# A change to a kernel

A Trainium2 kernel in raw Bass. Each change is traced through the code before it is run; then its result is given, and at the end why.

## The inputs

From the reference program:

~~~python
kernel_name = 'mk_conv_preact_d1_conv_nchw64_bc1bca'
_drawn_inputs = setup_inputs
def setup_inputs(seed: int = 0):
    np.random.seed(seed)
    _w = jnp.asarray
    def _rec_inputs():
        import jax
        import jax.numpy as jnp
        _gk = jax.random.key(seed)
        x = -7.109e-05 + 0.9999 * jax.random.normal(jax.random.fold_in(_gk, 1), (16, 64, 256, 256), jnp.float32)
        return x
    x = _rec_inputs()
    def _L0_conv_setup():
        import jax, jax.numpy as jnp
        import numpy as np
        EPS = 1e-08
        QMAX = 127.0
        def _act_quant(x):
            xc = jnp.clip(x, -8.0, 8.0)
            s = jnp.maximum(jnp.max(jnp.abs(jax.lax.stop_gradient(xc))), EPS) / QMAX
            x_int = jnp.clip(jnp.round(xc / s), -QMAX, QMAX)
            return xc + jax.lax.stop_gradient(x_int * s - xc)
        def _weight_quant(w):
            s = jnp.maximum(jnp.mean(jnp.abs(w), axis=(1, 2, 3), keepdims=True), EPS)
            w_q = jnp.clip(jnp.round(w / s), -1.0, 1.0)
            return w + jax.lax.stop_gradient(w_q * s - w)
        key = jax.random.key(seed)
        k1, k2 = jax.random.split(key)
        x = jax.random.normal(k1, (16, 64, 256, 256), dtype=jnp.float32)
        w = jax.random.normal(k2, (64, 64, 1, 1), dtype=jnp.float32) * np.sqrt(2.0 / 64.0)
        return {'x': x, 'weight': w}
    _L0_conv_all = _L0_conv_setup()
    _L0_conv_in = {k: v for k, v in _L0_conv_all.items() if k in ('weight', )}
    del _L0_conv_all
    return {
        "x": x,
        "L0_conv_weight": _L0_conv_in["weight"],
    }
def setup_inputs(seed=0):
    import zlib
    import numpy as np
    out = dict(_drawn_inputs(seed))
    spreads = {}
    factors = {}
    for name, (base, spread) in spreads.items():
        noise = np.random.default_rng([zlib.crc32(name.encode()), seed]).standard_normal(out[name].shape)
        drawn = base * np.exp(spread * noise) if base else spread * noise
        out[name] = jnp.asarray(drawn.astype(out[name].dtype))
    for name, factor in factors.items():
        out[name] = (out[name] * factor).astype(out[name].dtype)
    return out
~~~

## The kernel

This version passes the check below. Lines that stand in the diff are not repeated here, as marked.

~~~python
from contextlib import ExitStack
import concourse.bass as bass
from concourse import mybir
ALU = mybir.AluOpType
ACT = mybir.ActivationFunctionType
AX_X = mybir.AxisListType.X
F32 = mybir.dt.float32
BF16 = mybir.dt.bfloat16
P = 128
COLS = 4096
HALF = COLS // 2
KEPT = 4
RING1 = 7
# ... lines 14 to 55 stand in the diff
            return ctx.enter_context(nc.sbuf_tensor(name, shape, dt))
        def sem(name):
            return ctx.enter_context(nc.semaphore(name))
        ring = sb("ring", [P, SLOTS, COLS])
        halves = ring[:, :, :].rearrange("p s (h f) -> p (s h) f", h=2)
        levels = sb("levels", [P, 2, HALF])
        ints = sb("ints", [P, 2, HALF], BF16)
        kept_squares = levels[:, 0, :]
        act_junk = [ints[:, 0, b * 1024:(b + 1) * 1024] for b in range(2)]
        dve_junk = [ints[:, 1, b * SUM_DVE:(b + 1) * SUM_DVE] for b in range(2)]
# ... lines 66 to 79 stand in the diff
        row_stats = sb("row_stats", [P, 2, TILES])
        act_affine = sb("act_affine", [P, 2, TILES])
        tile_affine = sb("tile_affine", [P, 2, 2, 1])
        out_scale = sb("out_scale", [P, 1])
# ... lines 84 to 90 stand in the diff
        def small(cols):
# ... lines 92 to 130 stand in the diff
        part_made = sem("part_made")
        mean_made = sem("mean_made")
        mean_kept = sem("mean_kept")
        squared = sem("squared")
        maxed = sem("maxed")
        var_made = sem("var_made")
        var_kept = sem("var_kept")
# ... lines 138 to 143 stand in the diff
        quant_ready = sem("quant_ready")
        vec_step = sem("vec_step")
        loaded = [sem(f"loaded{s}") for s in range(SLOTS)]
        tile_affine_set = sem("tile_affine_set")
        scaled = sem("scaled")
        round_done = sem("round_done")
        clip_done = sem("clip_done")
        multiplied = sem("multiplied")
        combined = sem("combined")
        kept_stored = [sem(f"kept_stored{c}") for c in range(KEPT)]
        stored = [sem(f"stored{s}") for s in range(SLOTS)]
        def slot1(i):
            return (i + SHIFT) % RING1
# ... lines 157 to 263 stand in the diff
            act.wait_ge(var_kept, 1)
            nc.scalar.activation(std, var_eps, ACT.Sqrt).then_inc(std_guess, 1)
            act.wait_ge(peak_spread, 1)
            nc.scalar.activation(amax[:, 0:1], peak_ps, ACT.Sqrt).then_inc(amax_guess, 1)
            act.wait_ge(quant_ready, 1)
            def store(t, c):
                s = slot2(t, c)
                done = kept_stored[c] if isinstance(t, int) and t == 0 and c < KEPT else stored[s]
                act.wait_ge(combined, t * (2 * TC) + 2 * (c + 1))
# ... lines 273 to 280 stand in the diff
                    s = slot2(t, c)
                    if isinstance(t, int) and t == 0 and c < KEPT:
                        act.wait_ge(kept_loaded[c], 16)
                    else:
                        act.wait_ge(loaded[s], 16 * uses2(t, c))
                    for h in range(2):
                        if not (isinstance(t, int) and t == 0 and c == 0):
                            act.wait_ge(round_done, t * (2 * TC) + (2 * c + h - 1))
                        nc.scalar.activation(levels[:, h, :], halves[:, 2 * s + h, :], ACT.Identity,
                                             bias=tile_affine[:, a, 1, :],
# ... lines 291 to 300 stand in the diff
        def _(dve):
            steps = [0]
            def then(instruction):
# ... lines 304 to 386 stand in the diff
            half_rstd = group_stats[:, 1, :]
            dve.wait_ge(std_guess, 1)
            then(nc.vector.reciprocal(work[:, 0, :], std))
# ... lines 390 to 409 stand in the diff
            then(nc.vector.tensor_tensor(amax[:, 3:4], amax[:, 2:3], amax[:, 0:1], ALU.add))
            then(nc.vector.reciprocal(amax[:, 4:5], amax[:, 3:4]))
            then(nc.vector.tensor_scalar(amax[:, 5:6], amax[:, 4:5], 4.0 * QMAX, None, ALU.mult))
            then(nc.vector.tensor_scalar(act_affine[:, 0, :], row_stats[:, 1, :], amax[:, 5:6], None, ALU.mult))
            then(nc.vector.tensor_tensor(act_affine[:, 1, :], act_affine[:, 0, :], row_stats[:, 0, :], ALU.mult))
            nc.vector.tensor_scalar(out_scale[:, :], amax[:, 3:4], 0.5 / QMAX, w_small[:, 1:2],
                                    ALU.mult, ALU.mult).then_inc(quant_ready, 1)
            dve.wait_ge(quant_ready, 1)
            def quantise(h, u):
                dve.wait_ge(scaled, u + 1)
                nc.vector.tensor_scalar(ints[:, h, :], levels[:, h, :], ROUND, -ROUND,
                                        ALU.add, ALU.add).then_inc(round_done, 1)
                dve.wait_ge(round_done, u + 1)
                nc.vector.tensor_scalar(ints[:, h, :], ints[:, h, :], QMAX, -QMAX,
                                        ALU.min, ALU.max).then_inc(clip_done, 1)
            def combine(s, h, u):
                dve.wait_ge(multiplied, u + 1)
                part = halves[:, 2 * s + h, :]
                nc.vector.scalar_tensor_tensor(part, product[:, h, :], out_scale[:, :], part,
                                               ALU.mult, ALU.add).then_inc(combined, 1)
            quantise(0, 0)
            def row_tile(t, last=False):
                for c in range(TC):
                    for h in range(2):
                        u = t * (2 * TC) + (2 * c + h)
                        if not (last and c + 1 == TC and h == 1):
# ... lines 436 to 484 stand in the diff
            pe.wait_ge(quant_ready, 1)
            def row_tile(t):
                for c in range(TC):
                    for h in range(2):
                        u = t * (2 * TC) + (2 * c + h)
                        pe.wait_ge(clip_done, u + 1)
                        if not (isinstance(t, int) and t == 0 and c == 0):
                            pe.wait_ge(combined, u - 1)
                        for n in range(HALF // BANK):
                            mm = pe.matmul(product[:, h, n * BANK:(n + 1) * BANK], w_lhsT[:, :],
                                           ints[:, h, n * BANK:(n + 1) * BANK], start=True, stop=True)
                        mm.then_inc(multiplied, 1)
            row_tile(0)
            with pe.Fori(1, TILES) as t:
                row_tile(t)
_INS = ['x', 'L0_conv_weight']
_OUTS = [((16, 64, 256, 256), 'float32')]
def kernel(**inputs):
    import numpy as _np
    import concourse.bacc as _bacc
    from concourse import mybir as _mybir
    from concourse.bass_utils import run_bass_kernel_spmd as _run
    nc = _bacc.Bacc("TRN2", target_bir_lowering=False, num_devices=1)
    arrays, args = {}, []
    for name in _INS:
        a = _np.ascontiguousarray(inputs[name])
        arrays[f"in_{name}_dram"] = a
        args.append(nc.dram_tensor(f"in_{name}_dram", a.shape, _mybir.dt.from_np(a.dtype), kind="ExternalInput").ap())
    for i, (shape, dtype) in enumerate(_OUTS):
        dt = _mybir.dt.from_np(_np.dtype(dtype))
        args.append(nc.dram_tensor(f"out_{i}_dram", shape, dt, kind="ExternalOutput").ap())
    preact_quant_conv_kernel(nc, *args)
    r = _run(nc, [arrays], core_ids=[0])
    return r.results[0]["out_0_dram"]
~~~

## The check

Each version is built for the chip and then run in the instruction-level simulator with its race detector on. The run must end, and the outputs must be finite and agree with the reference within bounds. A version can fail by a data race, a semaphore race, a deadlock, NaN or inf, wrong values, a read of memory that it has not written, or a refusal by the build. The simulator fills memory that was never written with NaN and refuses most reads of bytes that still belong to an earlier tile.

## Change 1, to the kernel above

~~~diff
--- before.py
+++ after.py
@@ -14,42 +14,43 @@
 RING2 = 8
 SLOTS = RING1 + KEPT
 TURN = 2 * RING1
+PRE = 8
 BANK = 512
-R = 8
 GROUPS_NORM = 32
 GN_EPS = 1e-5
 QUANT_EPS = 1e-8
 QMAX = 127.0
 CLIP = 8.0
 ROUND = 1.5 * 2**23
+SUM_PE = 5 * BANK
 SUM_DVE = BANK
+SUM_ACT = COLS - SUM_PE - SUM_DVE
 def preact_quant_conv_kernel(nc: bass.Bass, x: bass.AP, weight: bass.AP, out: bass.AP):
     B, C, H, W = x.shape
     PIX = H * W
     CO = weight.shape[0]
     assert CO == C and 2 * C == P
-    CH_G = C // GROUPS_NORM
-    group_size = CH_G * PIX
-    Q = P // R
-    CLASSES = R // CH_G
-    GP = P // CLASSES
-    CHUNKS = B * C // R
-    TILES = B * C // P
-    TC = PIX // COLS
-    SHORT = (PIX - KEPT * COLS) // Q
-    TURNS = (CHUNKS - TC) // TURN
-    SHIFT = (-(CHUNKS - RING1)) % RING1
+    group_size = C // GROUPS_NORM * PIX
+    TILES = B
+    TC = C * PIX // (P * COLS)
+    CHUNKS = TILES * TC
+    N1 = CHUNKS - TC
+    REST = TC - KEPT
+    USES = REST + N1
+    TURNS = (N1 - PRE) // TURN
+    SHIFT = (-(USES - RING1)) % RING1
     EARLY = SLOTS + KEPT
-    assert PIX // Q == COLS and TC * R == P and TILES * TC == CHUNKS
-    assert TC + TURNS * TURN == CHUNKS and TURNS == 2 * KEPT and EARLY < TC and TC == 2 * RING2
-    def sum_split(cols):
-        by_pe = {COLS: 5 * BANK, SHORT: 4 * BANK}[cols]
-        return by_pe, cols - by_pe - SUM_DVE
-    x_2d = x.rearrange("b c h w -> (b c) (h w)")
-    x_first = x_2d[0:P, KEPT * COLS:PIX].rearrange("(k r) (q f) -> k q r f", r=R, q=Q)
-    x_groups = x_2d.rearrange("(k r) (q f) -> k q r f", r=R, q=Q)
-    x_rows = x_2d.rearrange("(t p) (c f) -> t c p f", p=P, f=COLS)
-    out_rows = out.rearrange("b c h w -> (b c) (h w)").rearrange("(t p) (c f) -> t c p f", p=P, f=COLS)
+    GC = P // (group_size // COLS)
+    BLOCK1 = P // GC
+    BLOCK2 = BLOCK1 // TC
+    OWN = P // TC
+    assert GC == 4 and BLOCK1 == 32 and BLOCK2 == 4 and OWN == GC * BLOCK2
+    assert PRE + TURNS * TURN == N1 and TURNS * HALF == KEPT * COLS
+    assert TC < EARLY <= 2 * TC and TC == RING2 and REST <= RING1
+    flat = x.rearrange("b c h w -> (b c h w)")
+    x_chunks = flat.rearrange("(k p f) -> k p f", p=P, f=COLS)
+    x_rows = flat.rearrange("(t p c f) -> t c p f", p=P, c=TC, f=COLS)
+    out_rows = out.rearrange("b c h w -> (b c h w)").rearrange("(t p c f) -> t c p f", p=P, c=TC, f=COLS)
     w_rows = weight.rearrange("o i a b -> o (i a b)")
     with ExitStack() as ctx:
         def sb(name, shape, dt=F32):
@@ -66,14 +67,13 @@
         pair_junk = ints[:, 1, :]
         act_sums = sb("act_sums", [P, 2])
         dve_sums = sb("dve_sums", [P, 2])
-        kept_sums = sb("kept_sums", [P, KEPT])
-        kept_sq_sums = sb("kept_sq_sums", [P, 2 * KEPT])
-        kept_sq_maxs = sb("kept_sq_maxs", [P, 2 * KEPT])
-        kept_row = sb("kept_row", [P, 4])
-        kept_table = sb("kept_table", [P, TC])
-        group_stats = sb("group_stats", [P, 2, CHUNKS])
-        square_sums = sb("square_sums", [P, CHUNKS])
-        square_maxs = sb("square_maxs", [P, CHUNKS])
+        first_sums = sb("first_sums", [P, TC])
+        first_sum = sb("first_sum", [P, 1])
+        first_sq_sums = sb("first_sq_sums", [P, REST + TURNS])
+        first_sq_maxs = sb("first_sq_maxs", [P, REST + TURNS])
+        group_stats = sb("group_stats", [P, 2, N1 + 1])
+        square_sums = sb("square_sums", [P, N1 + 1])
+        square_maxs = sb("square_maxs", [P, N1 + 1])
         largest = sb("largest", [P, 1])
         peak = sb("peak", [1, 2])
         amax = sb("amax", [P, 8])
@@ -84,7 +84,9 @@
         w_small = sb("w_small", [P, 4])
         w_lhsT = sb("w_lhsT", [P, P], BF16)
         ident = sb("ident", [P, P])
-        neg_mean_of = sb("neg_mean_of", [P, P])
+        neg_mean1 = sb("neg_mean1", [P, P])
+        neg_mean2 = sb("neg_mean2", [P, P])
+        pick = sb("pick", [P, P])
         ones_row = sb("ones_row", [1, P])
         own_chunk = sb("own_chunk", [P, TC])
         bench, taken = levels[:, 1, :], [0]
@@ -92,39 +94,44 @@
             taken[0] += cols
             assert taken[0] <= HALF
             return bench[:, taken[0] - cols:taken[0]]
-        w_wide = small(P)
-        w_below = small(P)
+        w_dup = small(C)
+        w_below = small(C)
+        w_half = small(C // 2).bitcast(BF16)
         w_tern = small(P // 2).bitcast(BF16)
         ident_bf = small(P // 2).bitcast(BF16)
-        class_at = small(Q * CLASSES)
-        in_class = small(CLASSES)
-        var_eps = small(CHUNKS)
-        std = small(CHUNKS)
-        work = small(2 * CHUNKS).rearrange("p (s n) -> p s n", s=2)
-        by_row = small(2 * CHUNKS).rearrange("p (s t k) -> p s t k", s=2, t=TILES)
-        kept_work = small(TC)
+        in_block1 = small(P // BLOCK1)
+        in_block2 = small(P // BLOCK2)
+        heads1 = small(P // BLOCK1)
+        parity = small(2)
+        var_eps = small(N1 + 1)
+        std = small(N1 + 1)
+        work = small(2 * (N1 + 1)).rearrange("p (s n) -> p s n", s=2)
+        by_row = small(2 * N1).rearrange("p (s t k) -> p s t k", s=2, k=TC)
         product = ctx.enter_context(nc.psum_tensor("product", [P, 2, HALF], F32))
         banks = product[:, :, :].rearrange("p h (b n) -> p (h b) n", n=BANK)
         parts_ps = [banks[:, b, 0:SUM_DVE] for b in range(2)]
         means_ps = [banks[:, 2 + b, 0:1] for b in range(2)]
         w_ps = banks[:, 4, 0:P]
-        var_ps = banks[:, 5, 0:CHUNKS]
+        picked_ps = banks[:, 4, 0:2 * (N1 + 1)]
+        first_mean_ps = banks[:, 5, 0:1]
+        var_ps = banks[:, 5, 0:N1 + 1]
         row_ps = banks[0:1, 6, 0:P]
         peak_ps = banks[:, 7, 0:1]
-        w_cleared = sem("w_cleared")
         w_loaded = sem("w_loaded")
         filled = sem("filled")
         masked = sem("masked")
         masks_ready = sem("masks_ready")
-        consts_ready = sem("consts_ready")
+        ident_ready = sem("ident_ready")
+        matrices_ready = sem("matrices_ready")
         w_tern_ready = sem("w_tern_ready")
         w_transposed = sem("w_transposed")
         w_lhsT_ready = sem("w_lhsT_ready")
         kept_loaded = [sem(f"kept_loaded{c}") for c in range(KEPT)]
-        kept_summed = sem("kept_summed")
-        kept_means = sem("kept_means")
+        first_summed = sem("first_summed")
+        first_mean_made = sem("first_mean_made")
+        first_mean_kept = sem("first_mean_kept")
         kept_squared = sem("kept_squared")
-        kept_merged = sem("kept_merged")
+        first_merged = sem("first_merged")
         grouped = [sem(f"grouped{s}") for s in range(RING1)]
         act_summed = sem("act_summed")
         dve_summed = sem("dve_summed")
@@ -138,6 +145,7 @@
         std_guess = sem("std_guess")
         rows_maxed = sem("rows_maxed")
         row_turned = sem("row_turned")
+        picked = sem("picked")
         peak_kept = sem("peak_kept")
         peak_spread = sem("peak_spread")
         amax_guess = sem("amax_guess")
@@ -157,107 +165,112 @@
         def loads1(i, t):
             first = [k for k in range(RING1) if slot1(k) == slot1(i)][0]
             return t * (16 * TURN // RING1) + 16 * ((i - first) // RING1 + 1)
-        def cols1(i):
-            return SHORT if i < TC else COLS
         def slot2(t, c):
-            if isinstance(t, int) and t == 0 and c < EARLY:
-                return RING1 + c if c < KEPT else c - KEPT
-            return (c - EARLY + TC) % RING2
+            if isinstance(t, int) and t * TC + c < EARLY:
+                m = t * TC + c
+                return RING1 + m if m < KEPT else m - KEPT
+            return (c - EARLY + 2 * TC) % RING2
         def uses2(t, c):
-            if isinstance(t, int) and t == 0 and c < EARLY:
+            if isinstance(t, int) and t * TC + c < EARLY:
                 return 1
-            return t * (TC // RING2) + ((c - EARLY) // RING2 + 2)
+            return t + ((c - EARLY) // RING2 + 2)
         block = ctx.enter_context(nc.Block())
         @block.sync
         def _(sp):
             for c in range(KEPT):
                 sp.dma_start(ring[:, RING1 + c, :], x_rows[0, c]).then_inc(kept_loaded[c], 16)
-            def load1(i, t):
-                s = slot1(i)
-                k = t * TURN + i
-                src = x_first[i] if i < TC else x_groups[k]
+            for i in range(REST):
+                sp.dma_start(ring[:, slot1(i), :], x_rows[0, KEPT + i]).then_inc(grouped[slot1(i)], 16)
+            def load1(g, t):
+                i = REST + g
                 if i >= RING1:
                     sp.wait_ge(maxed, t * TURN + (i - RING1 + 1))
-                sp.dma_start(ring[:, s, 0:cols1(i)], src).then_inc(grouped[s], 16)
-            for i in range(TC):
-                load1(i, 0)
+                sp.dma_start(ring[:, slot1(i), :], x_chunks[t * TURN + (TC + g)]).then_inc(grouped[slot1(i)], 16)
+            for g in range(PRE):
+                load1(g, 0)
             with sp.Fori(0, TURNS) as t:
-                for i in range(TC, TC + TURN):
-                    load1(i, t)
+                for g in range(PRE, PRE + TURN):
+                    load1(g, t)
             def load2(t, c):
                 s = slot2(t, c)
-                first = isinstance(t, int) and t == 0
-                if first and c < SLOTS:
-                    sp.wait_ge(maxed, CHUNKS - SLOTS + c + 1)
-                elif first and c < EARLY:
-                    sp.wait_ge(kept_stored[c - SLOTS], 16)
+                m = t * TC + c
+                if isinstance(t, int) and m < SLOTS:
+                    sp.wait_ge(maxed, USES - SLOTS + m + 1)
+                elif isinstance(t, int) and m < EARLY:
+                    sp.wait_ge(kept_stored[m - SLOTS], 16)
                 else:
                     sp.wait_ge(stored[s], 16 * (uses2(t, c) - 1))
                 sp.dma_start(ring[:, s, :], x_rows[t, c]).then_inc(loaded[s], 16)
             for c in range(KEPT, TC):
                 load2(0, c)
-            with sp.Fori(1, TILES) as t:
+            for c in range(TC):
+                load2(1, c)
+            with sp.Fori(2, TILES) as t:
                 for c in range(TC):
                     load2(t, c)
             for c in range(KEPT):
                 sp.wait_ge(kept_stored[c], 16)
             for s in range(SLOTS):
-                last = max(n for n in range(KEPT, CHUNKS) if slot2(n // TC, n % TC) == s)
+                last = max(m for m in range(KEPT, CHUNKS) if slot2(m // TC, m % TC) == s)
                 sp.wait_ge(stored[s], 16 * uses2(last // TC, last % TC))
         @block.gpsimd
         def _(pool):
-            pool.memset(w_wide, 0.0).then_inc(w_cleared, 1)
             pool.memset(own_chunk[:, :], 1.0).then_inc(filled, 1)
-            pool.memset(class_at, 1.0).then_inc(filled, 1)
+            pool.memset(in_block1, 1.0).then_inc(filled, 1)
+            pool.memset(in_block2, 1.0).then_inc(filled, 1)
+            pool.memset(heads1, 0.0).then_inc(filled, 1)
             pool.memset(ident[:, :], 0.0).then_inc(filled, 1)
             pool.memset(ident_bf, 0.0).then_inc(filled, 1)
-            pool.wait_ge(filled, 4)
-            per_class = class_at.rearrange("p (q j) -> p q j", j=CLASSES)
-            tables = [(own_chunk[:, :], [[R, TC]], R), (per_class, [[R, Q], [CH_G, CLASSES]], CH_G)]
-            for table, steps, width in tables:
+            pool.wait_ge(filled, 6)
+            for m, width, n in ((ident[:, :], 1, P), (ident_bf, 1, P), (heads1, BLOCK1, P // BLOCK1)):
+                pool.affine_select(out=m, in_=m, compare_op=ALU.not_equal, fill=1.0, base=0,
+                                   pattern=[[-width, n]], channel_multiplier=1).then_inc(ident_ready, 1)
+            tables = [(own_chunk[:, :], OWN), (in_block1, BLOCK1), (in_block2, BLOCK2)]
+            for table, width in tables:
                 pool.affine_select(out=table, in_=table, compare_op=ALU.is_ge, fill=0.0, base=0,
-                                   pattern=[[-a, n] for a, n in steps], channel_multiplier=1).then_inc(masked, 1)
-            pool.wait_ge(masked, 2)
-            for table, steps, width in tables:
+                                   pattern=[[-width, P // width]], channel_multiplier=1).then_inc(masked, 1)
+            pool.wait_ge(masked, 3)
+            for table, width in tables:
                 pool.affine_select(out=table, in_=table, compare_op=ALU.is_ge, fill=0.0, base=width - 1,
-                                   pattern=steps, channel_multiplier=-1).then_inc(masks_ready, 1)
-            for m in (ident[:, :], ident_bf):
-                pool.affine_select(out=m, in_=m, compare_op=ALU.not_equal, fill=1.0, base=0,
-                                   pattern=[[-1, P]], channel_multiplier=1).then_inc(consts_ready, 1)
-        CONSTS = 2 + 2
+                                   pattern=[[width, P // width]], channel_multiplier=-1).then_inc(masks_ready, 1)
         @block.scalar
         def _(act):
-            act.wait_ge(w_cleared, 1)
-            for b in range(2):
-                rows = slice(b * C, (b + 1) * C)
-                act.dma_start(w_wide[rows, rows], w_rows).then_inc(w_loaded, 16)
-            def sums(i, t):
-                cols, share = cols1(i), sum_split(cols1(i))[1]
+            for h in range(2):
+                act.dma_start(w_dup[h:P:2, :], w_rows).then_inc(w_loaded, 16)
+            def sums(g, t):
+                i = REST + g
                 act.wait_ge(grouped[slot1(i)], loads1(i, t))
-                nc.scalar.activation(act_junk[i % 2][:, 0:share], ring[:, slot1(i), cols - share:cols], ACT.Copy,
-                                     accum_out=act_sums[:, i % 2:i % 2 + 1]).then_inc(act_summed, 1)
-            def squares(i, t):
-                k = t * TURN + i
-                chunk = ring[:, slot1(i), 0:cols1(i)]
+                nc.scalar.activation(act_junk[g % 2][:, 0:SUM_ACT], ring[:, slot1(i), COLS - SUM_ACT:COLS], ACT.Copy,
+                                     accum_out=act_sums[:, g % 2:g % 2 + 1]).then_inc(act_summed, 1)
+            def squares(g, t):
+                k = t * TURN + g
+                chunk = ring[:, slot1(REST + g), :]
                 act.wait_ge(mean_kept, k + 1)
                 nc.scalar.activation(chunk, chunk, ACT.Square, bias=group_stats[:, 0, bass.ds(k, 1)],
                                      accum_out=square_sums[:, bass.ds(k, 1)]).then_inc(squared, 1)
+            def squares_of_rest(i):
+                chunk = ring[:, slot1(i), :]
+                act.wait_ge(first_mean_kept, 1)
+                nc.scalar.activation(chunk, chunk, ACT.Square, bias=group_stats[:, 0, N1:N1 + 1],
+                                     accum_out=first_sq_sums[:, i:i + 1]).then_inc(squared, 1)
             def squares_of_kept(t):
-                act.wait_ge(kept_means, 1)
                 nc.scalar.activation(kept_squares, halves[:, bass.ds(t + 2 * RING1, 1), :], ACT.Square,
-                                     bias=kept_row[:, 1:2],
-                                     accum_out=kept_sq_sums[:, bass.ds(t, 1)]).then_inc(kept_squared, 1)
+                                     bias=group_stats[:, 0, N1:N1 + 1],
+                                     accum_out=first_sq_sums[:, bass.ds(t + REST, 1)]).then_inc(kept_squared, 1)
             def turn(t, last=False):
-                for i in range(TC, TC + TURN):
-                    if not (last and i + 1 == TC + TURN):
-                        sums(i + 1, t)
-                    squares(i, t)
-                    if i == TC + 1:
+                for g in range(PRE, PRE + TURN):
+                    if not (last and g + 1 == PRE + TURN):
+                        sums(g + 1, t)
+                    squares(g, t)
+                    if g == PRE + 1:
                         squares_of_kept(t)
-            sums(0, 0)
-            for i in range(TC):
-                sums(i + 1, 0)
-                squares(i, 0)
+            for i in range(REST):
+                squares_of_rest(i)
+                if i == 1:
+                    sums(0, 0)
+            for g in range(PRE):
+                sums(g + 1, 0)
+                squares(g, 0)
             with act.Fori(0, TURNS - 1) as t:
                 turn(t)
             turn(TURNS - 1, last=True)
@@ -273,8 +286,8 @@
                 act.dma_start(out_rows[t, c], ring[:, s, :]).then_inc(done, 16)
             def row_tile(t):
                 for c in range(TC):
-                    a = c // RING2
-                    if c % RING2 == 0:
+                    a = c // (TC // 2)
+                    if c % (TC // 2) == 0:
                         nc.scalar.activation(tile_affine[:, a, :, :], act_affine[:, :, bass.ds(t, 1)],
                                              ACT.Copy).then_inc(tile_affine_set, 1)
                         act.wait_ge(tile_affine_set, t * 2 + (a + 1))
@@ -291,10 +304,11 @@
                                              scale=tile_affine[:, a, 0, :]).then_inc(scaled, 1)
                     if c > 0:
                         store(t, c - 1)
-                    elif not isinstance(t, int):
+                    elif not (isinstance(t, int) and t == 0):
                         store(t - 1, TC - 1)
             row_tile(0)
-            with act.Fori(1, TILES) as t:
+            row_tile(1)
+            with act.Fori(2, TILES) as t:
                 row_tile(t)
             store(TILES - 1, TC - 1)
         @block.vector
@@ -304,83 +318,96 @@
                 steps[0] += 1
                 instruction.then_inc(vec_step, 1)
                 dve.wait_ge(vec_step, steps[0])
-            nc.vector.memset(ones_row[:, :], 1.0).then_inc(consts_ready, 1)
-            dve.wait_ge(masks_ready, 2)
-            then(nc.vector.tensor_reduce(in_class, class_at.rearrange("p (q j) -> p j q", j=CLASSES), AX_X, ALU.add))
-            nc.vector.tensor_scalar(neg_mean_of[:, :].rearrange("p (q j e) -> p q j e", q=Q, j=CLASSES),
-                                    in_class.rearrange("p (q j e) -> p q j e", q=1, e=1)
-                                    .broadcast_to([P, Q, CLASSES, CH_G]),
-                                    -1.0 / group_size, None, ALU.mult).then_inc(consts_ready, 1)
+            nc.vector.memset(ones_row[:, :], 1.0).then_inc(matrices_ready, 1)
+            dve.wait_ge(ident_ready, 3)
+            nc.vector.tensor_scalar(pick[:, :].rearrange("p (k j e) -> p k j e", k=TC, j=GC),
+                                    heads1.rearrange("p (k j e) -> p k j e", k=1, e=1)
+                                    .broadcast_to([P, TC, GC, BLOCK2]),
+                                    1.0, None, ALU.mult).then_inc(matrices_ready, 1)
+            then(nc.vector.tensor_reduce(parity, ident[:, :].rearrange("p (i h) -> p h i", h=2), AX_X, ALU.add))
+            dve.wait_ge(masks_ready, 3)
+            for m, table, width in ((neg_mean1, in_block1, BLOCK1), (neg_mean2, in_block2, BLOCK2)):
+                nc.vector.tensor_scalar(m[:, :].rearrange("p (q e) -> p q e", e=width),
+                                        table.rearrange("p (q e) -> p q e", e=1).broadcast_to([P, P // width, width]),
+                                        -1.0 / group_size, None, ALU.mult).then_inc(matrices_ready, 1)
             dve.wait_ge(w_loaded, 32)
-            then(nc.vector.tensor_reduce(w_small[:, 0:1], w_wide, AX_X, ALU.add, apply_absolute_value=True))
+            then(nc.vector.tensor_reduce(w_small[:, 0:1], w_dup, AX_X, ALU.add, apply_absolute_value=True))
             then(nc.vector.tensor_scalar(w_small[:, 1:2], w_small[:, 0:1], 1.0 / C, QUANT_EPS, ALU.mult, ALU.max))
             then(nc.vector.tensor_scalar(w_small[:, 2:3], w_small[:, 1:2], 0.5, None, ALU.mult))
             then(nc.vector.tensor_scalar(w_small[:, 3:4], w_small[:, 1:2], -0.5, None, ALU.mult))
-            then(nc.vector.tensor_scalar(w_below, w_wide, w_small[:, 3:4], None, ALU.is_lt))
-            nc.vector.scalar_tensor_tensor(w_tern, w_wide, w_small[:, 2:3], w_below,
-                                           ALU.is_gt, ALU.subtract).then_inc(w_tern_ready, 1)
+            then(nc.vector.tensor_scalar(w_below, w_dup, w_small[:, 3:4], None, ALU.is_lt))
+            then(nc.vector.scalar_tensor_tensor(w_half, w_dup, w_small[:, 2:3], w_below, ALU.is_gt, ALU.subtract))
+            nc.vector.tensor_tensor(w_tern.rearrange("p (i h) -> p i h", h=2),
+                                    w_half.rearrange("p (i h) -> p i h", h=1).broadcast_to([P, C, 2]),
+                                    parity.rearrange("p (i h) -> p i h", i=1).broadcast_to([P, C, 2]),
+                                    ALU.mult).then_inc(w_tern_ready, 1)
             dve.wait_ge(w_transposed, 1)
             nc.vector.tensor_copy(w_lhsT[:, :], w_ps).then_inc(w_lhsT_ready, 1)
-            for c in range(KEPT):
-                dve.wait_ge(kept_loaded[c], 16)
-                then(nc.vector.scalar_tensor_tensor(pair_junk, halves[:, 2 * (RING1 + c), :], 0.0,
-                                                    halves[:, 2 * (RING1 + c) + 1, :], ALU.add, ALU.add,
-                                                    accum_out=kept_sums[:, c:c + 1]))
-            then(nc.vector.tensor_reduce(kept_row[:, 0:1], kept_sums[:, :], AX_X, ALU.add))
-            nc.vector.tensor_scalar(kept_table[:, :], own_chunk[:, :], kept_row[:, 0:1], None,
-                                    ALU.mult).then_inc(kept_summed, 1)
-            def sums(i, t):
-                by_pe = sum_split(cols1(i))[0]
-                dve.wait_ge(part_made, t * TURN + (i + 1))
-                nc.vector.scalar_tensor_tensor(dve_junk[i % 2], parts_ps[i % 2], -float(group_size // GP),
-                                               ring[:, slot1(i), by_pe:by_pe + SUM_DVE], ALU.mult, ALU.add,
-                                               accum_out=dve_sums[:, i % 2:i % 2 + 1]).then_inc(dve_summed, 1)
-            def keep_mean(i, t):
-                k = t * TURN + i
+            for c in range(TC):
+                if c < KEPT:
+                    s = RING1 + c
+                    dve.wait_ge(kept_loaded[c], 16)
+                else:
+                    s = slot1(c - KEPT)
+                    dve.wait_ge(grouped[s], loads1(c - KEPT, 0))
+                then(nc.vector.scalar_tensor_tensor(pair_junk, halves[:, 2 * s, :], 0.0, halves[:, 2 * s + 1, :],
+                                                    ALU.add, ALU.add, accum_out=first_sums[:, c:c + 1]))
+            nc.vector.tensor_reduce(first_sum[:, :], first_sums[:, :], AX_X, ALU.add).then_inc(first_summed, 1)
+            dve.wait_ge(first_mean_made, 1)
+            nc.vector.tensor_copy(group_stats[:, 0, N1:N1 + 1], first_mean_ps).then_inc(first_mean_kept, 1)
+            def sums(g, t):
+                dve.wait_ge(part_made, t * TURN + (g + 1))
+                nc.vector.scalar_tensor_tensor(dve_junk[g % 2], parts_ps[g % 2], -float(group_size // BLOCK1),
+                                               ring[:, slot1(REST + g), SUM_PE:SUM_PE + SUM_DVE], ALU.mult, ALU.add,
+                                               accum_out=dve_sums[:, g % 2:g % 2 + 1]).then_inc(dve_summed, 1)
+            def keep_mean(g, t):
+                k = t * TURN + g
                 dve.wait_ge(mean_made, k + 1)
-                nc.vector.tensor_copy(group_stats[:, 0, bass.ds(k, 1)], means_ps[i % 2]).then_inc(mean_kept, 1)
-            def maxima(i, t):
-                k = t * TURN + i
-                dve.wait_ge(squared, k + 1)
-                nc.vector.tensor_reduce(square_maxs[:, bass.ds(k, 1)], ring[:, slot1(i), 0:cols1(i)], AX_X,
+                nc.vector.tensor_copy(group_stats[:, 0, bass.ds(k, 1)], means_ps[g % 2]).then_inc(mean_kept, 1)
+            def maxima(g, t):
+                k = t * TURN + g
+                dve.wait_ge(squared, k + (REST + 1))
+                nc.vector.tensor_reduce(square_maxs[:, bass.ds(k, 1)], ring[:, slot1(REST + g), :], AX_X,
+                                        ALU.max).then_inc(maxed, 1)
+            def maxima_of_rest(i):
+                dve.wait_ge(squared, i + 1)
+                nc.vector.tensor_reduce(first_sq_maxs[:, i:i + 1], ring[:, slot1(i), :], AX_X,
                                         ALU.max).then_inc(maxed, 1)
             def maxima_of_kept(t):
                 dve.wait_ge(kept_squared, t + 1)
-                return nc.vector.tensor_reduce(kept_sq_maxs[:, bass.ds(t, 1)], kept_squares, AX_X, ALU.max)
-            def merge_kept():
-                then(nc.vector.tensor_reduce(kept_row[:, 2:3], kept_sq_sums[:, :], AX_X, ALU.add))
-                nc.vector.scalar_tensor_tensor(square_sums[:, 0:TC], own_chunk[:, :], kept_row[:, 2:3],
-                                               square_sums[:, 0:TC], ALU.mult, ALU.add).then_inc(kept_merged, 1)
-                then(nc.vector.tensor_reduce(kept_row[:, 3:4], kept_sq_maxs[:, :], AX_X, ALU.max))
-                then(nc.vector.scalar_tensor_tensor(square_maxs[:, 0:TC], own_chunk[:, :], kept_row[:, 3:4],
-                                                    square_maxs[:, 0:TC], ALU.mult, ALU.max))
+                return nc.vector.tensor_reduce(first_sq_maxs[:, bass.ds(t + REST, 1)], kept_squares, AX_X, ALU.max)
+            def merge_first():
+                nc.vector.tensor_reduce(square_sums[:, N1:N1 + 1], first_sq_sums[:, :], AX_X,
+                                        ALU.add).then_inc(first_merged, 1)
+                then(nc.vector.tensor_reduce(square_maxs[:, N1:N1 + 1], first_sq_maxs[:, :], AX_X, ALU.max))
             def turn(t, last=False):
-                for i in range(TC, TC + TURN):
-                    if not (last and i + 2 >= TC + TURN):
-                        sums(i + 2, t)
-                    if not (last and i + 1 >= TC + TURN):
-                        keep_mean(i + 1, t)
+                for g in range(PRE, PRE + TURN):
+                    if not (last and g + 2 >= PRE + TURN):
+                        sums(g + 2, t)
+                    if not (last and g + 1 >= PRE + TURN):
+                        keep_mean(g + 1, t)
                     else:
                         dve.wait_ge(var_made, 1)
                         nc.vector.tensor_scalar(var_eps, var_ps, -1.0, GN_EPS,
                                                 ALU.mult, ALU.add).then_inc(var_kept, 1)
-                    maxima(i, t)
-                    if i == TC + 1:
+                    maxima(g, t)
+                    if g == PRE + 1:
                         if last:
                             then(maxima_of_kept(t))
-                            merge_kept()
+                            merge_first()
                         else:
                             maxima_of_kept(t)
+            maxima_of_rest(0)
             sums(0, 0)
+            maxima_of_rest(1)
             sums(1, 0)
+            maxima_of_rest(2)
             keep_mean(0, 0)
-            for i in range(TC):
-                sums(i + 2, 0)
-                keep_mean(i + 1, 0)
-                maxima(i, 0)
-            dve.wait_ge(mean_kept, TC)
-            then(nc.vector.tensor_tensor(kept_work, own_chunk[:, :], group_stats[:, 0, 0:TC], ALU.mult))
-            nc.vector.tensor_reduce(kept_row[:, 1:2], kept_work, AX_X, ALU.add).then_inc(kept_means, 1)
+            maxima_of_rest(3)
+            for g in range(PRE):
+                sums(g + 2, 0)
+                keep_mean(g + 1, 0)
+                maxima(g, 0)
             with dve.Fori(0, TURNS - 1) as t:
                 turn(t)
             turn(TURNS - 1, last=True)
@@ -390,20 +417,22 @@
             then(nc.vector.tensor_tensor(work[:, 1, :], work[:, 0, :], var_eps, ALU.mult))
             then(nc.vector.tensor_tensor(work[:, 0, :], work[:, 1, :], std, ALU.add))
             then(nc.vector.reciprocal(half_rstd, work[:, 0, :]))
-            dve.wait_ge(maxed, CHUNKS)
+            dve.wait_ge(maxed, USES)
             then(nc.vector.tensor_tensor(work[:, 0, :], square_maxs[:, :], half_rstd, ALU.mult))
             then(nc.vector.tensor_tensor(work[:, 1, :], work[:, 0, :], half_rstd, ALU.mult))
             nc.vector.tensor_reduce(largest[:, :], work[:, 1, :], AX_X, ALU.max).then_inc(rows_maxed, 1)
-            own = own_chunk[:, :].rearrange("p (t k) -> p t k", t=1).broadcast_to([P, TILES, TC])
-            stats = group_stats[:, :, :].rearrange("p s (t k) -> p s t k", k=TC)
-            for i in range(2):
-                then(nc.vector.tensor_tensor(by_row[:, i, :, :], stats[:, i, :, :], own, ALU.mult))
-            then(nc.vector.tensor_reduce(row_stats[:, :, :], by_row, AX_X, ALU.add))
             dve.wait_ge(row_turned, 1)
             then(nc.vector.tensor_reduce(peak[:, 0:1], row_ps, AX_X, ALU.max))
             then(nc.vector.tensor_scalar(peak[:, 0:1], peak[:, 0:1], 4.0, CLIP * CLIP, ALU.mult, ALU.min))
             nc.vector.tensor_scalar(peak[:, 1:2], peak[:, 0:1], QUANT_EPS * QUANT_EPS, None,
                                     ALU.max).then_inc(peak_kept, 1)
+            own = own_chunk[:, :].rearrange("p (t k) -> p t k", t=1).broadcast_to([P, TILES - 1, TC])
+            dve.wait_ge(picked, 1)
+            for i in range(2):
+                at = picked_ps[:, i * (N1 + 1):i * (N1 + 1) + N1].rearrange("p (t k) -> p t k", k=TC)
+                then(nc.vector.tensor_tensor(by_row[:, i, :, :], at, own, ALU.mult))
+            then(nc.vector.tensor_reduce(row_stats[:, :, 1:TILES], by_row, AX_X, ALU.add))
+            then(nc.vector.tensor_copy(row_stats[:, :, 0:1], group_stats[:, :, N1:N1 + 1]))
             dve.wait_ge(amax_guess, 1)
             then(nc.vector.reciprocal(amax[:, 1:2], amax[:, 0:1]))
             then(nc.vector.tensor_tensor(amax[:, 2:3], amax[:, 1:2], peak_ps, ALU.mult))
@@ -436,49 +465,51 @@
                             quantise(1 - h, u + 1)
                         combine(slot2(t, c), h, u)
             row_tile(0)
-            with dve.Fori(1, TILES - 1) as t:
+            row_tile(1)
+            with dve.Fori(2, TILES - 1) as t:
                 row_tile(t)
             row_tile(TILES - 1, last=True)
         @block.tensor
         def _(pe):
-            pe.wait_ge(consts_ready, CONSTS)
+            pe.wait_ge(matrices_ready, 4)
             pe.wait_ge(w_tern_ready, 1)
             pe.matmul(w_ps, w_tern, ident_bf, start=True, stop=True).then_inc(w_transposed, 1)
-            def part(i, t):
-                by_pe = sum_split(cols1(i))[0]
+            def part(g, t):
+                i = REST + g
                 pe.wait_ge(grouped[slot1(i)], loads1(i, t))
-                for n in range(by_pe // BANK):
-                    mm = pe.matmul(parts_ps[i % 2], neg_mean_of[:, :], ring[:, slot1(i), n * BANK:(n + 1) * BANK],
-                                   start=(n == 0), stop=(n + 1 == by_pe // BANK))
+                for n in range(SUM_PE // BANK):
+                    mm = pe.matmul(parts_ps[g % 2], neg_mean1[:, :], ring[:, slot1(i), n * BANK:(n + 1) * BANK],
+                                   start=(n == 0), stop=(n + 1 == SUM_PE // BANK))
                 mm.then_inc(part_made, 1)
-            def mean(i, t):
-                pe.wait_ge(dve_summed, t * TURN + (i + 1))
-                pe.matmul(means_ps[i % 2], neg_mean_of[:, :], dve_sums[:, i % 2:i % 2 + 1], start=True, stop=False)
-                if i < TC:
-                    if i == 0:
-                        pe.wait_ge(kept_summed, 1)
-                    pe.matmul(means_ps[i % 2], neg_mean_of[:, :], kept_table[:, i:i + 1], start=False, stop=False)
-                pe.wait_ge(act_summed, t * TURN + (i + 1))
-                pe.matmul(means_ps[i % 2], neg_mean_of[:, :], act_sums[:, i % 2:i % 2 + 1],
+            def mean(g, t):
+                pe.wait_ge(dve_summed, t * TURN + (g + 1))
+                pe.matmul(means_ps[g % 2], neg_mean1[:, :], dve_sums[:, g % 2:g % 2 + 1], start=True, stop=False)
+                pe.wait_ge(act_summed, t * TURN + (g + 1))
+                pe.matmul(means_ps[g % 2], neg_mean1[:, :], act_sums[:, g % 2:g % 2 + 1],
                           start=False, stop=True).then_inc(mean_made, 1)
             def turn(t, last=False):
-                for i in range(TC, TC + TURN):
-                    mean(i, t)
-                    if not (last and i + 2 >= TC + TURN):
-                        part(i + 2, t)
+                for g in range(PRE, PRE + TURN):
+                    mean(g, t)
+                    if not (last and g + 2 >= PRE + TURN):
+                        part(g + 2, t)
+            pe.wait_ge(first_summed, 1)
+            pe.matmul(first_mean_ps, neg_mean2[:, :], first_sum[:, :], start=True, stop=True).then_inc(first_mean_made, 1)
             part(0, 0)
             part(1, 0)
-            for i in range(TC):
-                mean(i, 0)
-                part(i + 2, 0)
+            for g in range(PRE):
+                mean(g, 0)
+                part(g + 2, 0)
             with pe.Fori(0, TURNS - 1) as t:
                 turn(t)
             turn(TURNS - 1, last=True)
-            pe.wait_ge(kept_merged, 1)
-            pe.wait_ge(squared, CHUNKS)
-            pe.matmul(var_ps, neg_mean_of[:, :], square_sums[:, :], start=True, stop=True).then_inc(var_made, 1)
+            pe.wait_ge(first_merged, 1)
+            pe.matmul(var_ps[:, N1:N1 + 1], neg_mean2[:, :], square_sums[:, N1:N1 + 1], start=True, stop=True)
+            pe.wait_ge(squared, USES)
+            pe.matmul(var_ps[:, 0:N1], neg_mean1[:, :], square_sums[:, 0:N1], start=True, stop=True).then_inc(var_made, 1)
             pe.wait_ge(rows_maxed, 1)
             pe.matmul(row_ps, largest[:, :], ident[:, :], start=True, stop=True).then_inc(row_turned, 1)
+            pe.matmul(picked_ps, pick[:, :], group_stats[:, :, :].rearrange("p s n -> p (s n)"),
+                      start=True, stop=True).then_inc(picked, 1)
             pe.wait_ge(peak_kept, 1)
             pe.matmul(peak_ps, ones_row[:, :], peak[:, 1:2], start=True, stop=True).then_inc(peak_spread, 1)
             pe.wait_ge(w_lhsT_ready, 1)
~~~

### Trace

1. The hunks in order.
 - Constants: 8 row chunks per tile, group blocks of 32 and 4 partitions.
 - SBUF: `first_*` replaces `kept_*`; `neg_mean1`, `neg_mean2`, `pick` are added; statistics get N1+1 columns.
 - Bench: `w_dup`, `w_half`, block tables, `heads1`, `parity`.
 - PSUM: `picked_ps` shares bank 4 with `w_ps`; `first_mean_ps` shares bank 5 with `var_ps`.
 - Semaphores: `ident_ready`, `matrices_ready`, `first_*`, `picked` replace the old ones.
 - Slots, SP loads, Pool masks, ACT squares, DVE sums and merge, row statistics, PE statistics, and tile 1 peeled on ACT and DVE.

2. Constants. TC = 64·65536/(128·4096) = 8, CHUNKS 128, N1 120, REST 4, USES 124, TURNS = 112/14 = 8, SHIFT = (−117)%7 = 2, EARLY 15. GC = 128/32 = 4, BLOCK1 32, BLOCK2 4, OWN 16. The asserts hold: 8+112 = 120, 8·2048 = 4·4096, 8 < 15 ≤ 16.

3. Layout. In `x_rows` a partition holds 32768 contiguous elements, so p = 2·channel + half and a two-channel group is 4 partitions. In `x_chunks` a channel takes 16 partitions and a group 32. `neg_mean2` and `neg_mean1` match these. Output uses the `x_rows` layout.

4. Does the weight matrix follow the interleaving? `w_dup[h:P:2, :]` puts channel co on rows 2co and 2co+1, filling all 128 rows, so the removed clearing is not needed. `parity[p,h]` sums `ident[p,2i+h]`, which is 1 where p%2 = h. The product gives `w_tern[2co+h, 2ci+h']` nonzero only for equal halves; transposition gives the right `lhsT`. The stride-2 partition step is in dim 0 of a DMA; the Trainium skill's one-row rule in the SBUF page names compute engines, and its DMA rule takes the partition from dim 0. The two DMAs touch disjoint rows, and `w_loaded` reaches 32 only when both have landed.

5. Masks. Six memsets meet `filled` 6; three selects meet `ident_ready` 3; three meet `masked` and three `masks_ready`. `heads1` is 1 at p = 32n. DVE waits for `ident_ready` before `pick` and `parity`, and for `masks_ready` before the two matrices. `matrices_ready` gets 1+1+2 = 4, which PE waits for. PE's reads of `ident_bf` and `ident` are ordered through those DVE waits.

6. Space. The bench uses 64+64+32+64+64+4+32+4+2+121+121+242+240 = 1054 of 2048 columns. SBUF: ring 180224, levels 16384, ints 8192, small tensors about 5268; total 210068 bytes against about 212,800. The margin of about 2,700 covers modest padding on some two dozen small tensors.

7. Loads in pass 1. Rest loads i = 0..3 take slots 2,3,4,5; g = 0,1,2 take 6,0,1 unwaited; g = 3 (i = 7, slot 2) waits `maxed` 1, incremented by `maxima_of_rest(0)`. In general use i waits for maximum i−6. The last chunk index is 7·14+8+21 = 127. `loads1` adds 32 per turn, two uses per slot.

8. Could the opening stall? DVE sums eight chunks after `kept_loaded` and `grouped` at 16; `first_summed` lets PE write `first_mean_ps`; DVE copies it and ACT squares rest 0 and 1. ACT then does `sums(0,0)` on slot 6, already loaded, then rest 2 and 3. DVE needs `squared` 1, `part_made` 1, `squared` 2, `part_made` 2, `squared` 3, `mean_made` 1, `squared` 4: each producer precedes without a return dependency. At g = 0, `sums(2,0)` reads i = 6, unwaited. At trip g the load i = g+6 needs `maxed` g, while 4+g maxima are already issued. No cycle appears.

9. Middle trip, reused buffers. PE `part(g+2)` follows `mean(g)`, which waited for `dve_summed` g+1, so bank g%2 has been read. `sums(g+2)` on DVE comes after `keep_mean(g)`, so PE's later `mean(g+2)` cannot overrun `means_ps`. ACT `sums(g+2)` follows `squares(g)`, which waited for `mean_kept` g+1, protecting `act_sums`. `kept_squares` is rewritten at t+1 only after a `mean_kept` issued behind `maxima_of_kept(t)`.

10. Sums. The five-bank part times −4096 gives the sum over 32 partitions divided by 32, restored by the second matmul. ACT covers the remaining 1024 columns. `first_sq_sums` has 4+8 columns, all written before `merge_first`, which waits for `kept_squared` 8. ACT reads the kept slots after `first_mean_kept`, itself behind DVE's `kept_loaded` waits.

11. Last trip. `first_merged` comes at g = 9 of turn 7; `squared` reaches 124 after `squares(21)`, whose mean was kept at g = 20. Then `var_made` releases DVE. Does the second `start=True` in bank 5 destroy column N1? The Trainium skill's PSUM page says the flag clears bits, not data, over the bank. Column N1 is not accumulated again and stays readable.

12. Row statistics. `pick` copies partition 32·((p%16)/4) to p, and `own_chunk` selects chunk p/16; these name the same group. Columns 0..119 map to tiles 1..15, N1 to tile 0. `picked_ps` has 242 columns. Its PE write follows `rows_maxed`, behind DVE's copy of `w_ps` in a strict FIFO. `tensor_tensor` has only one PSUM input.

13. Pass 2 slots. m = 4..10 use slots 0..6 and wait `maxed` 114+m; slot 0's last use was u = 117, needing 118. m = 11..14 take 7..10 after `kept_stored`. m = 15 takes slot 0 as use 2; m = 16 slot 1 as use 2; m = 22 slot 7 as use 2, after m = 11 is stored. `store(t - 1, TC - 1)` at t = 2 gives slot 0, matching m = 15; `store(0, 7)` uses slot 3. The final waits cover every slot.

14. Row pipeline. `tile_affine` changes every four chunks with counts 2t+a+1. `round_done` skips only tile 0 chunk 0. PE writes `product` after `quant_ready`, when DVE has finished all statistics banks.

15. No fault was found. The riskiest new access is reading `var_ps[:, N1]` after a second start in its bank, closed by the clearing of bits only; next comes the strided weight load. The forecast is a pass.

Verdict before the run: it passes the check (chance of passing: 82 in 100).

### Result

The version passed the check. It also gave the right result on a Trainium2 chip.

## Why change 1 passed

A near version deadlocked:

~~~text
DeadlockException: Deadlock detected!
simulate(): machine quiescent with 8 timeline(s) still parked — deadlock:
  Core 0: ACT waits for DVE, DVE waits for ACT.
  The program has branches, so an instruction said to be still to come may never run.
  Core 0: ACT is stuck at I-764 (DMACopy, kernel.py:286): combined (Sem159) is 31 and must be >= 32. DVE I-1590 (TensorScalarPtr, kernel.py:458) would add 1, but comes 2 instructions after I-1586, where DVE is stuck; 32 more instructions would add to it.
[cut]
~~~

From that version to this one:

~~~diff
--- before.py
+++ after.py
@@ -309,5 +309,4 @@
             row_tile(0)
             row_tile(1)
-            store(1, TC - 1)
             with act.Fori(2, TILES) as t:
                 row_tile(t)
~~~

Peeling tile 1 on ACT, with `row_tile(1)` before `act.Fori(2, TILES)`, could most easily have broken at the tile boundary. DVE runs one half ahead: for u = 31 (t = 1, c = 7, h = 1) it issues `quantise(1 - h, u + 1)` before `combine(slot2(t, c), h, u)`. So the 32nd `combined` needs `scaled` at 33, which only ACT's first activation of tile 2 gives.

The near version put `store(1, TC - 1)` between the two. That store waits for 1·16 + 2·8 = 32, ahead of that activation. The message shows ACT at its DMACopy with `combined` 31 of 32, and DVE stopped two instructions before the one that would add 1. Round, clip, combine fits this, so DVE's stop is likely the wait for `scaled` 33; the message does not name that semaphore.

This version drops that line and leaves only the loop's own store, which the near version also had: at c = 0 of t = 2, `store(t - 1, TC - 1)` follows both activations. These need `round_done` 31 and 32, which DVE reaches before u = 31. `scaled` then reaches 33, DVE passes, and `combined` reaches 32. The new condition `elif not (isinstance(t, int) and t == 0)` does the same for tile 0, storing its last chunk inside `row_tile(1)`.

The rule comes from the code: ACT must not wait for a half's combine before scaling the next half. The message confirms the cycle.

The trace in hindsight. The forecast was right. Steps 8, 9 and 11 to 13 carried it, on the opening order, buffer reuse, bank 5 and the slots. The gap is in steps 13 and 14: 13 gave the deferred store's slot 0 but not its place after the next tile's activations, and 14 left out DVE's look-ahead, so the riskiest dependency was never traced. The pass, with the right result on a chip, settles step 15's doubts in this kernel: column N1 after a second start in bank 5, and the strided weight load. It also settles step 6's question whether the tensors fit in SBUF.

To carry over. When a tile is peeled out of a software-pipelined loop, check where the previous tile's last store stands: if the consumer needs the next tile's first input before finishing that chunk, the store's wait must follow that input's issue on its queue.
